# A change to a kernel

A Trainium2 kernel in raw Bass. Each change is traced through the code before it is run; then its result is given, and at the end why.

## The inputs

The reference program's inputs, by name, type and shape:

~~~text
x: float32 [64, 64, 128]
ctx_1024: float32 [64, 64, 128]
mask_Bx1x1xS2_bf1: bool [64, 1, 1, 64]
g_xattn: float32 [2]
g_ffn: float32 [2]
L0_xattn_Wq: float32 [128, 128]
L0_xattn_bq: float32 [128]
L0_xattn_Wqa: float32 [128, 16]
L0_xattn_bqa: float32 [16]
L0_xattn_Wk: float32 [128, 128]
L0_xattn_bk: float32 [128]
L0_xattn_Wka: float32 [128, 16]
L0_xattn_bka: float32 [16]
L0_xattn_Wv: float32 [128, 128]
L0_xattn_bv: float32 [128]
L0_xattn_Wt: float32 [128, 128]
L0_xattn_bt: float32 [128]
L0_xattn_Wp: float32 [128, 128]
L0_xattn_bp: float32 [128]
L0_ffn_W_router: float32 [128, 8]
L0_ffn_b_router: float32 [8]
L0_ffn_W1: float32 [8, 128, 512]
L0_ffn_b1: float32 [8, 512]
L0_ffn_W2: float32 [8, 512, 128]
L0_ffn_b2: float32 [8, 128]
L1_xattn_Wq: float32 [128, 128]
L1_xattn_Wk: float32 [128, 128]
L1_xattn_Wv: float32 [128, 128]
L1_xattn_Wo: float32 [128, 128]
L1_ffn_router_w: float32 [8, 128]
L1_ffn_w1: float32 [8, 128, 512]
L1_ffn_w2: float32 [8, 512, 128]
~~~

## The kernel

This version passes the check below. Parts that the changes do not touch are left out, as marked.

~~~python
from contextlib import ExitStack
import concourse.bass as bass
from concourse import mybir
ALU = mybir.AluOpType
ACT = mybir.ActivationFunctionType
F32 = mybir.dt.float32
F16 = mybir.dt.float16
U32 = mybir.dt.uint32
I32 = mybir.dt.int32
U8 = mybir.dt.uint8
AX = mybir.AxisListType.X
ds = bass.ds
P = 128
D = 128
SEQ = 64
NB = 64
NTOK = NB * SEQ
NT = NTOK // P
CT_TILES = 4
CHUNK = CT_TILES * P
NC = NTOK // CHUNK
NP = NC // 2
# ... lines 23 to 26 left out
E, FF, TOPK = 8, 512, 2
FC = FF // P
SLOTS = NTOK * TOPK
TILE = 256
CAP = NTOK + TILE
ROW16 = 2 * D + 4
# ... lines 33 to 50 left out
def build(nc, A, out):
    ctx = ExitStack()
    with ctx:
        def sb(name, shape, dt=F32):
            return ctx.enter_context(nc.sbuf_tensor(name, shape, dt))
        def sem(name):
            return ctx.enter_context(nc.semaphore(name))
        xs = [nc.dram_tensor(f"xs{l}", [XS_ROWS, ROW16 // 2], U32).ap() for l in range(2)]
        ys = [nc.dram_tensor(f"ys{l}", [Y_ROWS, D], F32).ap() for l in range(2)]
        qk_dram = [nc.dram_tensor(n, [NC, QK_ROWS, HG, CHUNK], F16).ap() for n in ("q_parts", "k_parts")]
        nmax_dram = nc.dram_tensor("max_rows", [2, HG, HG, HG * CHUNK], F16).ap()
        mask_dram = nc.dram_tensor("mask_row", [NT, P], F16).ap()
        X = sb("X", [P, NT, D + E])
        XN = sb("XN", [P, NT, D])
# ... lines 65 to 78 left out
        ident16 = sb("ident16", [P, P], F16)
        tri16 = sb("tri16", [P, P], F16)
        ones16 = sb("ones16", [P, P], F16)
# ... lines 82 to 86 left out
        id_tok = sb("id_tok", [P, NT, TOPK], U32)
        id_pad = sb("id_pad", [P, 2 * E, 2], U32)
# ... lines 89 to 102 left out
        oh = sb("oh", [P, TOPK, NT, E])
        sel16 = sb("sel16", [P, NT, E], F16)
        cum16 = sb("cum16", [P, E], F16)
# ... lines 106 to 109 left out
        wgt = sb("wgt", [P, NT, TOPK])
        adr = sb("adr", [P, TOPK, NT])
        adr_i = sb("adr_i", [P, TOPK, NT], U32)
        pack = sb("pack", [P, 2, CT_TILES, TOPK, ROW16], F16)
        turn = sb("turn", [1, XS_LEAD])
        zrow = sb("zrow", [P, ROW16], F16)
# ... lines 116 to 130 left out
        fixadr_i = sb("fixadr_i", [P, E], U32)
        mask_u8 = sb("mask_u8", [NT, P], U8)
        mask_f = sb("mask_f", [NT, P])
        mask16 = sb("mask16", [NT, P], F16)
        mask_bias = sb("mask_bias", [P, NT])
        w1h = sb("w1h", [P, E * FF], F16)
        w1l = sb("w1l", [P, E * FF], F16)
        w2 = sb("w2", [P, E * FF])
        WORK = int(109.5 * 1024)
        work = sb("work", [P, WORK // 4])
        def at(kb, shape, dt=F32):
            size = {F32: 4, U32: 4, F16: 2}[dt]
            n = 1
            for s in shape:
                n *= s
            a = int(kb * 256)
            assert a + n * size // 4 <= WORK // 4, (kb, shape)
            v = work[:, a:a + n * size // 4]
            if dt is not F32:
                v = v.bitcast(dt)
            names = "abcdef"[:len(shape)]
            if len(shape) > 1:
                v = v.rearrange(f"p ({' '.join(names)}) -> p {' '.join(names)}",
                                **{k: s for k, s in zip(names[1:], shape[1:])})
            return v
# ... lines 156 to 184 left out
        padt = at(94, [E, 2, ROW16], F16)
        b2b = at(104, [E * D])
        xin = at(0, [XS_LEAD, 2, ROW16], F16)
        xgT = at(8.25, [2, 2, TILE], F16)
        hid = at(10.25, [2, FC, TILE])
        yrow = at(18.5, [XS_LEAD, 2, D])
        yc = at(44, [4, CT_TILES, TOPK, D])
        fixs = at(104, [7, ROW16], F16)
        qmask = at(0, [2, HG, HG, CHUNK], F16)
        kmask = at(77.5, [2, HG, HG, CHUNK], F16)
        p16 = at(40, [2, 2, 1024], F16)
        q3 = at(32, [2, HG, CHUNK], F16)
        k3 = w2[:, 0:3 * HG * CHUNK // 2].bitcast(F16).rearrange("p (u r n) -> p u r n", u=3, r=HG)
        rmaxq = at(48, [2, CT_TILES, H])
        nmax = at(48.5, [CT_TILES * H])
        nmax16 = at(48.75, [2, CT_TILES * H], F16)
        nmaxT = at(49, [P], F16)
        orec = at(49.25, [32])
        onorm = at(49.5, [2, HP * 2 * DH])
        oT = at(50.5, [2, P])
        v9h = at(68, [2, CT_TILES, H, 2, DH + 1], F16)
        v9l = at(72.5, [2, CT_TILES, H, 2, DH + 1], F16)
# ... lines 207 to 212 stand in the diff
        PF = PS[:, :, :].rearrange("p b n -> p (b n)")
        def banks(b, n):
            return PF[:, b * 512:b * 512 + n]
        w_late = sem("w_late")
        w_in = sem("w_in")
        x_in = [sem(f"x_in{c}") for c in range(NC)]
        pool_step = sem("pool_step")
        consts = sem("consts")
        dve_step = sem("dve_step")
        fold_ps = sem("fold_ps")
        xn_done = sem("xn_done")
        xt_ps, xt_done = sem("xt_ps"), sem("xt_done")
        c_ps, c_done = sem("c_ps"), sem("c_done")
        soft = {k: sem(f"soft_{k}") for k in ("logits", "shifted", "exp", "weights", "wT", "blocks", "pooled",
                                              "pooled_sb", "projected", "head_prod")}
        gsem = {k: sem(f"g_{k}") for k in ("moving", "ps", "sb")}
        v_ps, u_done = sem("v_ps"), sem("u_done")
        att_ps, x1_done = sem("att_ps"), sem("x1_done")
        gates = sem("gates")
        fold_in = sem("fold_in")
        rt = [{k: sem(f"r{l}_{k}") for k in ("xn", "mask", "rank", "rank_read", "ranked", "count", "packed")}
# ... lines 234 to 240 stand in the diff
        fix_read, fix_kept = sem("fix_read"), sem("fix_kept")
        w1_in = [[sem(f"w1_in{l}_{u}") for u in range(2)] for l in range(2)]
        w2_in = sem("w2_in")
        pack_hi, pack_lo = sem("pack_hi"), sem("pack_lo")
        w1_lo = [sem(f"w1_lo{l}") for l in range(2)]
        ff = {k: [sem(f"f_{k}{u}") for u in range(n)] for k, n in
              (("xin", XS_LEAD), ("xT", 2), ("xT_sb", 2), ("up", 2), ("hid", 2), ("y", 2), ("yrow", 2), ("turn", 1),
               ("stored", XS_LEAD), ("biased", 1))}
        rounds = [TILES[l] // XS_LEAD for l in range(2)]
        before = [0, rounds[0]]
        y_in = [sem(f"y_in{u}") for u in range(2)]
        x_ff = [sem(f"x_ff{l}") for l in range(2)]
        xn3, x3t_ps, x3t_sb = sem("xn3"), sem("x3t_ps"), sem("x3t_sb")
        qk_ps, qk_hi, qk_lo = sem("qk_ps"), sem("qk_hi"), sem("qk_lo")
        qk_out = [sem(f"qk_out{u}") for u in range(2)]
        mask_rows, mask_T, mask_sb, mask_out = (sem(f"mask_{k}") for k in ("rows", "T", "sb", "out"))
        blank = sem("blank")
        qk_in = [sem(f"qk_in{u}") for u in range(2)]
# ... lines 259 to 268 left out
        stored = sem("stored")
        YC = (2, 4)
        def y_slot(l, c):
            if l == 0:
                return c % 2, y_in[c % 2], 16 * (c // 2 + 1)
            return c % 4, ff["xin"][c % 4], 32 * (before[1] + rounds[1]) + 16 * (c // 4 + 1)
        block = ctx.enter_context(nc.Block())
        def wait(engine, s, value):
            if not (isinstance(value, int) and value == 0):
                engine.wait_ge(s, value)
        def expert_tiles(engine, l, step):
            for q in range(XS_LEAD):
                step(0, q)
            with engine.Fori(1, TILES[l] // XS_LEAD) as i:
                for q in range(XS_LEAD):
                    step(i, q)
        def tiles(c):
            return slice(c * CT_TILES, (c + 1) * CT_TILES)
        def cols(c):
# ... lines 288 to 304 stand in the diff
        V_BANK, V_PREV = (4, 4, 4, 4, 4, 5, 4, 5), (None, 0, 1, 2, 3, None, 4, 5)
        DE, DEE = D + E, D + 2 * E
        PART_STORES = 3 * 16
        QK_LOADS = 3 + HG
        LEAD = 6
        G0, G1 = -LEAD - 2, NT + 10
        BANK_RANK = (6, 7)
        BANK_Q, BANK_K = (2, 5), (4, 5)
        RANK0, TOTAL0 = 320, 384
        def attended_ps(c):
            return banks(2 * (c % 2), 1024).rearrange("p (b n) -> p b n", b=2)[:, :, 0:2 * DEE]\
                .rearrange("p b (s n) -> p b s n", s=2)
        def by_bank(x):
            return x.rearrange("p (b s) n -> p b s n", b=2)
        def chunk_at(g, lead):
            k, rest = divmod(g - lead, CT_TILES)
            return k if rest == 0 and 0 <= k < NC else None
        def pair_at(g, lead):
            k, rest = divmod(g - lead, 2 * CT_TILES)
            return k if rest == 0 and 0 <= k < NP else None
        @block.gpsimd
        def _(pool):
# ... lines 327 to 352 left out
            g.iota(id_tok[:], [[TOPK * P, NT], [1, TOPK]], base=0, channel_multiplier=TOPK)
# ... lines 354 to 360 left out
            g.tensor_copy(lane[:], lane_i[:]).then_inc(consts, 1)
            g.memset(zrow[:], 0.0).then_inc(zero, 1)
            g.memset(w2blk, 0.0)
            g.memset(g32, 0.0)
            then(g.memset(padt, 0.0))
            pid = padt.bitcast(U32)
            g.tensor_copy(pid[:, :, :, D:D + 1], id_pad[:, E:2 * E, :].unsqueeze(3)).then_inc(consts, 1)
            pool.wait_ge(consts, 2)
            for e in range(2):
                g.dma_start(w1raw[:, e, :], A["w1_0"][e]).then_inc(w1_in[0][e], 16)
            g.dma_start(xs[0][FIX0:FIX0 + E * TILE, :].rearrange("(s u p) n -> p s u n", u=2, p=P),
                        padt.bitcast(U32)).then_inc(spare, 16)
            pool.wait_ge(spare, 16)
            g.tensor_copy(pid[:, :, :, D:D + 1], id_pad[:, 0:E, :].unsqueeze(3)).then_inc(consts, 1)
            def scatter(l, c, parts=range(CT_TILES)):
                pool.wait_ge(rt[l]["packed"], c + 1)
                pool.wait_ge(rt[l]["ranked"], c // 2 + 1)
                for s in parts:
# ... lines 379 to 385 stand in the diff
                    g.tensor_tensor(turn[:, q:q + 1], lane[0:1, :], lane[0:1, :], ALU.mult).then_inc(ff["turn"][0], 1)
                    for u in range(2):
                        g.indirect_dma_start(
                            ys[l], bass.IndirectOffsetOnAxis(xin[:, q, u, :].bitcast(U32)[:, D:D + 1], 0),
                            yrow[:, q, u, :], None).then_inc(ff["stored"][q], 16)
                expert_tiles(pool, l, step)
            pool.wait_ge(fold_in, 4)
            g.tensor_copy(X[:, :, D:DE], bc(crow_lg, 1, NT))
            for e in range(E):
                pool.wait_ge(xn_done, e + 1)
                g.tensor_tensor(X[:, tiles(e), 0:D], X[:, tiles(e), 0:D], bc(crow, 1, CT_TILES), ALU.add).then_inc(x_plus, 1)
                if e < 2:
                    continue
                pool.wait_ge(w1_lo[0], e - 1)
                g.dma_start(w1raw[:, e % 2, :], A["w1_0"][e]).then_inc(w1_in[0][e % 2], 16)
            for c in range(NC):
                scatter(0, c)
            experts(0)
# ... lines 404 to 407 left out
            for step in range(NT + 16):
                if step < NT:
# ... lines 410 to 412 left out
                    g.tensor_tensor(p16[:, step % 2, 1, :], pexp[:, step % 2, :], p16[:, step % 2, 0, :],
                                    ALU.subtract).then_inc(p_lo, 1)
# ... lines 415 to 417 left out
            pool.wait_ge(table, 2)
            for u in range(2):
                pool.wait_ge(scat[1][u], 16 * CT_TILES * TOPK * (NC // 2))
            for q in range(E - 1):
                g.indirect_dma_start(fixs[:, q, :].bitcast(U32), None, xs[1][0:FIX0, :],
                                     bass.IndirectOffsetOnAxis(fixadr_i[:, q:q + 1], 0)).then_inc(fix_read, 16)
            experts(1)
        def load_rows(sp, l, i_tile, q):
            for u in range(2):
                r = sp.value_load(rows_i[0:1, ds(i_tile * 2 + u, 1)], min_val=0, max_val=XS_ROWS - P)
                sp.dma_start(xin[:, q, u, :].bitcast(U32), xs[l][ds(r, P), :]).then_inc(ff["xin"][q], 16)
        def y_rows(l, c):
            return ys[l][c * CHUNK * TOPK:(c + 1) * CHUNK * TOPK, :].rearrange("(s p k) d -> p s (k d)", p=P, k=TOPK)
# ... lines 431 to 434 left out
        def _(sp):
            def parts_store(which, c, parts16, s_):
                for third, part in enumerate(QK_PARTS[which]):
                    rows = qk_dram[which][c, third * 32:(third + 1) * 32]
                    sp.dma_start(rows.rearrange("i r n -> r i n"), parts16[:, part, :]).then_inc(s_, 16)
            for c in range(NC):
                sp.dma_start(X[:, tiles(c), 0:D], x_rows[:, tiles(c), :]).then_inc(x_in[c], 16)
                sp.dma_start(ctx_tok[:, tiles(c), :], c_rows[:, tiles(c), :]).then_inc(x_in[c], 16)
                if c == 1:
                    sp.dma_start(W[:], A["W"].rearrange("w i o -> i w o")).then_inc(w_in, 16)
                    sp.dma_start(wa[:], A["wa"].rearrange("w i o -> i w o")).then_inc(w_in, 16)
                    sp.dma_start(wr[:], A["wr"].rearrange("w i o -> i w o")).then_inc(w_in, 16)
                    sp.dma_start(brb[:], A["br"].partition_broadcast(P)).then_inc(w_in, 16)
                    sp.dma_start(bcol[:], A["bcol"]).then_inc(w_in, 16)
                    sp.dma_start(bacol[:], A["bacol"]).then_inc(w_in, 16)
                    sp.dma_start(bpb[:], A["bp"].partition_broadcast(P)).then_inc(w_in, 16)
                    sp.dma_start(g4[:], A["g"].partition_broadcast(P)).then_inc(w_in, 16)
            sp.dma_start(b1[:], A["b1"]).then_inc(w_late, 16)
            sp.dma_start(b2b, A["b2"].partition_broadcast(P)).then_inc(w_late, 16)
            sp.dma_start(mask_u8[:], A["mask"]).then_inc(w_late, 16)
            sp.dma_start(w2[:].rearrange("p (e c d) -> p e c d", e=E, c=FC),
                         A["w2_0"].rearrange("e (c p) d -> p e c d", p=P)).then_inc(w_late, 16)
            sp.wait_ge(zero, 1)
            for e in range(E):
                sp.dma_start(xs[1][e * CAP:(e + 1) * CAP, :].rearrange("(p m) n -> p m n", p=P),
# ... lines 460 to 477 stand in the diff
                    load_rows(sp, l, i * XS_LEAD + q, q)
                expert_tiles(sp, l, step)
                for q in range(XS_LEAD):
                    sp.wait_ge(ff["stored"][q], STORED * (before[l] + rounds[l]))
            def y_load(l, c):
                slot, s_, _ = y_slot(l, c)
                if c >= YC[l]:
                    sp.wait_ge(x_ff[l], c - YC[l] + 1)
                sp.dma_start(yc[:, slot, :, :, :].rearrange("p s k d -> p s (k d)"), y_rows(l, c)).then_inc(s_, 16)
            experts(0)
            y_load(0, 0)
            y_load(0, 1)
            sp.wait_ge(mask_rows, 1)
            sp.dma_start(mask_dram, mask16[:]).then_inc(mask_out, 16)
            def blocks(dst, which, c, s_):
                for j in range(HG):
                    sp.dma_start(dst[j:QK_ROWS:HG, c % 2, j, :, :], qk_dram[which][c, j:QK_ROWS:HG]).then_inc(s_, 16)
            def load(c):
# ... lines 496 to 505 left out
                row = mask_dram[tiles(c), :].rearrange("s p -> (s p)").unsqueeze(0).unsqueeze(1)
# ... lines 507 to 529 left out
            for c in range(NC):
# ... lines 531 to 533 left out
                elif c % 2 == 0 and c + 5 < NC:
                    y_load(0, c + 4)
                    y_load(0, c + 5)
                sp.wait_ge(qk_lo, NC + c + 1)
                parts_store(0, c, q16[:, c % 2, :, :], qk_out[c % 2])
                if c in (5, 6):
                    sp.wait_ge(qk_out[(c - 5) % 2], PART_STORES * (NC // 2 + 3))
                    if c == 5:
                        sp.wait_ge(mask_out, 16)
                    load(c - 5)
            for u in range(2):
                sp.wait_ge(qk_out[u], PART_STORES * NC)
            for c in range(NC):
                load_blocks(c)
                load_max(c)
                if c + 2 < NC:
                    load(c + 2)
# ... lines 551 to 555 left out
            sp.wait_ge(table, 2)
            sp.wait_ge(fix_read, 16 * (E - 1))
            sp.dma_start(xs[1][FIX0:FIX0 + (E - 1) * P, :].rearrange("(q p) n -> p q n", p=P), fixs.bitcast(U32)).then_inc(fix_kept, 16)
            sp.wait_ge(fix_kept, 16)
            for u in range(2):
                sp.wait_ge(scat[1][u], 16 * CT_TILES * TOPK * (NC // 2))
            experts(1)
            for c in range(NC):
                y_load(1, c)
            sp.wait_ge(stored, 16 * NC)
        @block.tensor
        def _(pe):
# ... lines 568 to 579 left out
            def q_logits(c):
# ... lines 581 to 583 left out
                mm(PS[j:j + 32, 6 + c // 4, :], wqqa, xnT[:, cols(c)]).then_inc(soft["logits"], 1)
            def load(c):
# ... lines 586 to 588 left out
                for s in range(CT_TILES):
                    ins = t.transpose(PS[:, XT_BANK[c], s * P:(s + 1) * P], XN[:, c * CT_TILES + s, :], ident[:])
# ... lines 591 to 608 left out
            def weights_transposed(r, a):
                pe.wait_ge(soft["weights"], 2 * r + a + 1)
# ... lines 611 to 617 left out
            def pool_(r, a):
                src, w = ((XN, wq), (ctx_tok, wk))[r]
# ... lines 620 to 629 left out
            def keys(a):
# ... lines 631 to 641 left out
                ins.then_inc(soft["logits"], 1)
            def values(c):
# ... lines 644 to 658 left out
            def route_rank(l, p):
                pe.wait_ge(rt[l]["mask"], p + 1)
                if p >= 1:
                    pe.wait_ge(rt[l]["rank_read"], p)
                    pe.wait_ge(rt[l]["count"], p)
                t0 = pair(p).start
                for s in range(2 * CT_TILES):
                    o = PS[:, BANK_RANK[l], RANK0 + s * E:RANK0 + (s + 1) * E]
                    mm(o, ones16[:], cum16[:], stop=False)
                    for b in range(s):
                        mm(o, ones16[:], sel16[:, t0 + b, :], start=False, stop=False)
                    ins = mm(o, tri16[:], sel16[:, t0 + s, :], start=False)
                ins.then_inc(rt[l]["rank"], 1)
            def route_total(l):
                pe.wait_ge(rt[l]["count"], NP)
                mm(PS[:, BANK_RANK[l], TOTAL0:TOTAL0 + E], ones16[:], cum16[:]).then_inc(rt[l]["rank"], 1)
            def key_parts(c):
                pe.wait_ge(u_done, NC)
                if c >= 2:
                    pe.wait_ge(qk_lo, c - 1)
                mm(PS[:, BANK_K[c % 2], :], wk1T, ctT[:, cols(c)]).then_inc(qk_ps, 1)
# ... lines 680 to 685 stand in the diff
                elif step == "weights":
                    weights_transposed(m, n)
                elif step == "pool":
                    pool_(m, n)
                elif step == "keys":
                    keys(m)
                elif step == "fold":
                    (fold_transposed, fold_router)[m]()
                elif step == "choose":
                    route_rank(0, m)
                for c in (2 * m, 2 * m + 1):
                    if step == "values":
# ... lines 698 to 704 stand in the diff
                if l == 1:
                    pe.wait_ge(w2_in, 16)
                pe.wait_ge(table, l + 1)
                def gather(i, q):
                    v, m = q % 2, (i + i0) * (XS_LEAD // 2) + q // 2
                    pe.wait_ge(f["xin"][q], (i + i0) * 32 + 32)
                    wait(pe, f["xT_sb"][v], m)
                    o = PS[:, v, 0:TILE].bitcast(F16).rearrange("p (h u n) -> p h u n", h=2, u=2)
                    for u in range(2):
                        for h in range(2):
                            ins = t.transpose(o[:, h, u, :], xin[:, q, u, h * D:(h + 1) * D], ident16[:])
                    ins.then_inc(f["xT"][v], 1)
                def up(i, q, e):
                    v, m = q % 2, (i + i0) * (XS_LEAD // 2) + q // 2
                    pe.wait_ge(f["xT_sb"][v], m + 1)
                    wait(pe, f["hid"][v], m)
                    for c in range(FC):
                        o = PF[:, (2 + 2 * v) * 512 + c * TILE:(2 + 2 * v) * 512 + (c + 1) * TILE]
# ... lines 723 to 736 left out
                def round_(i, first, last):
                    for q in range(XS_LEAD):
                        if q < XS_LEAD - 1:
                            gather(i, q + 1)
                        elif not last:
# ... lines 742 to 745 left out
                        elif not first:
# ... lines 747 to 757 left out
            for c in range(NC):
# ... lines 759 to 761 left out
                for s in range(CT_TILES):
                    ins = t.transpose(PS[:, c % 2, s * P:(s + 1) * P], XN[:, c * CT_TILES + s, :], ident[:])
                ins.then_inc(x3t_ps, 1)
                if c >= 2:
                    pe.wait_ge(qk_lo, NC + c - 1)
# ... lines 767 to 822 left out
            for g in range(G0, G1):
# ... lines 824 to 834 left out
                if k is not None:
                    pe.wait_ge(n_ready, k + 1)
                    before_rank = (g - 15) // 8 + 1
                    if before_rank >= 1:
                        pe.wait_ge(rt[1]["rank_read"], before_rank)
                    t.transpose(PS[:, 7, 0:P // 2].bitcast(F16), nmax16.rearrange("p k n -> p (k n)"), ident16[:])\
# ... lines 841 to 847 left out
                    ins.then_inc(v9_ps, 1)
                k = pair_at(g, 15)
                if k is not None:
                    pe.wait_ge(v9_lo, min(2 * k + 5, NC))
                    route_rank(1, k)
            route_total(1)
            experts(1)
        @block.scalar
        def _(act):
            a = nc.scalar
            act.wait_ge(w_in, 16 * NW)
            a.activation(gt[:], g4[:], ACT.Tanh).then_inc(gates, 1)
            def load(c):
                act.wait_ge(xt_ps, c + 1)
                a.activation(xnT[:, cols(c)], PS[:, XT_BANK[c], :], ACT.Copy).then_inc(xt_done, 1)
                act.wait_ge(c_ps, c + 1)
                a.activation(ctT[:, cols(c)], PS[:, CT_BANK[c], :], ACT.Copy).then_inc(c_done, 1)
            def fold_copied():
                act.wait_ge(fold_ps, 2)
# ... lines 867 to 878 stand in the diff
            for step, m, n in ORDER:
                half = slice(n * 512, (n + 1) * 512)
                if step == "load":
                    load(m)
                elif step == "logits":
                    act.wait_ge(soft["shifted"], 2 * m + n + 1)
                    a.activation(se[:, half], sl[:, half], ACT.Exp, scale=float(DH) ** -0.5).then_inc(soft["exp"], 1)
                elif step == "pool":
                    act.wait_ge(soft["pooled"], 2 * m + n + 1)
                    a.activation(xp[:, half], PS[:, 2 + n, :], ACT.Copy).then_inc(soft["pooled_sb"], 1)
                elif step == "keys":
                    act.wait_ge(gsem["ps"], m + 1)
                    act.wait_ge(consts, 2)
                    a.activation(g32[:, m * NB // 2:(m + 1) * NB // 2, 0:H], PS[:, 2 + m, :].rearrange("p (b h) -> p b h", h=H),
                                 ACT.Copy).then_inc(gsem["sb"], 1)
                elif step == "fold" and m == 0:
                    fold_copied()
                elif step == "keyparts":
                    for c in (2 * m, 2 * m + 1):
                        act.wait_ge(qk_ps, c + 1)
                        act.wait_ge(soft["pooled"], 4)
                        if c >= 2:
                            act.wait_ge(qk_out[c % 2], PART_STORES * (c // 2))
                        a.activation(k16[:, c % 2, 0, :], PS[:, BANK_K[c % 2], :], ACT.Copy).then_inc(qk_hi, 1)
                elif step == "choose":
# ... lines 904 to 906 left out
                elif step == "rows":
                    for c in (2 * m, 2 * m + 1):
                        route_copy(0, c)
            def experts(l):
                f, i0 = ff, before[l]
                act.wait_ge(table, l + 1)
                act.wait_ge(w_late, 16 * NL)
                def step(i, q):
# ... lines 915 to 918 left out
                    if l == 0:
                        e = act.value_load(eidx_i[0:1, l, ds(i * XS_LEAD + q, 1)], min_val=0, max_val=E - 1)
                        for c in range(FC):
                            ins = a.activation(hid[:, v, c, :], PF[:, b * 512 + c * TILE:b * 512 + (c + 1) * TILE],
                                               ACT.Relu, bias=b1[:, ds(e * FC + c, 1)], scale=1 / WSCALE)
                    else:
                        ins = a.activation(hid[:, v, :, :].rearrange("p c n -> p (c n)"), banks(b, 1024),
                                           ACT.Gelu, scale=1 / WSCALE)
# ... lines 927 to 930 left out
            a.activation(mask_bias[:], PS[:, 4, 0:NT], ACT.Copy).then_inc(mask_sb, 1)
            act.wait_ge(ff["stored"][XS_LEAD - 1], STORED * rounds[0])
            def blanked(m, s_):
                a.activation(m.rearrange("p j r n -> p (j r n)").rearrange("p (m n) -> p m n", n=2 * D),
                             bc(zrow[:, 0:2 * D], 1, HG * HG * CHUNK // (2 * D)), ACT.Copy).then_inc(s_, 1)
            blanked(kmask[:, 0, :, :, :], k_blank)
            for c in range(NC):
                if c == 1:
                    blanked(qmask[:, 0, :, :, :], q_blank)
                elif c == 2:
                    blanked(kmask[:, 1, :, :, :], k_blank)
                elif c == 4:
                    blanked(qmask[:, 1, :, :, :], q_blank)
                act.wait_ge(x3t_ps, c + 1)
                a.activation(xnT1[:, c % 2, :], PS[:, c % 2, :], ACT.Copy).then_inc(x3t_sb, 1)
                act.wait_ge(qk_ps, NC + c + 1)
                if c >= 2:
                    act.wait_ge(qk_out[c % 2], PART_STORES * (NC // 2 + c // 2))
                a.activation(q16[:, c % 2, 0, :], PS[:, BANK_Q[c % 2], :], ACT.Copy, scale=QK_SCALE[0])\
                    .then_inc(qk_hi, 1)
            act.wait_ge(mask_sb, 1)
            for g in range(G0, G1):
                T = g
                if 0 <= T < NT:
# ... lines 955 to 961 left out
                    a.activation(p16[:, T % 2, 0, :], pexp[:, T % 2, :], ACT.Copy).then_inc(p_hi, 1)
                T = g - 3
                if 0 <= T < NT:
# ... lines 965 to 967 left out
                    for h2 in range(2):
                        ph = slice(h2 * 64, h2 * 64 + 64)
                        ins = a.activation(oT[ph, T % 2, :].rearrange("p (b q) -> p b q", b=2),
                                           PS[ph, 5, 0:2 * P].rearrange("p (b h q) -> p b h q", b=2, h=2)[:, :, h2, :],
                                           ACT.Copy)
                    ins.then_inc(oT_sb, 1)
                k = chunk_at(g, 3 - LEAD)
                if k is not None:
# ... lines 976 to 978 left out
                    a.activation(nmaxT, PS[:, 7, 0:P // 2].bitcast(F16), ACT.Copy).then_inc(nT_sb, 1)
                k = chunk_at(g, -2)
                if k is not None:
# ... lines 982 to 985 left out
                    for hb in range(2):
                        ph = slice(hb * 64, hb * 64 + 64)
                        ins = a.activation(v9h[ph, k % 2, :, :, hb, 0:DH].rearrange("p s h d -> p (s h) d"),
                                           PS[ph, 7, :].rearrange("p (n d) -> p n d", d=DH), ACT.Copy)
# ... lines 990 to 1001 left out
            for c in range(NC):
                act.wait_ge(x_ff[1], c + 1)
                act.dma_start(out_rows[:, tiles(c), :], X[:, tiles(c), 0:D]).then_inc(stored, 16)
        @block.vector
        def _(dve):
# ... lines 1007 to 1012 left out
            def tt(o, x, y, op):
                return v_.tensor_tensor(o, x, y, op)
            def norm_scale(t):
# ... lines 1016 to 1026 left out
                for _ in range(3):
# ... lines 1028 to 1030 left out
            def norm_rows(t, slot, done):
                for s in range(t.stop - t.start):
                    T = t.start + s
                    ins = v_.tensor_scalar(XN[:, slot + s, :], X[:, T, 0:D], mv[:, T, 0:1], rstd[:, T:T + 1],
                                           ALU.subtract, ALU.mult)
# ... lines 1036 to 1041 left out
            def split_w1(l, raw, e):
# ... lines 1043 to 1045 left out
                v_.scalar_tensor_tensor(out=w1l[:, o], in0=raw[:, e % 2, :], scalar=WSCALE, in1=w1h[:, o],
                                        op0=ALU.mult, op1=ALU.subtract).then_inc(w1_lo[l], 1)
            def load(c):
# ... lines 1049 to 1053 left out
                if c == 0:
# ... lines 1055 to 1057 left out
                    v_.tensor_scalar(centre, ident[:], 1 / D, None, ALU.subtract)
# ... lines 1059 to 1078 left out
            def shift(r, a):
# ... lines 1080 to 1082 left out
                if r == 0:
                    dve.wait_ge(soft["logits"], 4 * (a + 1))
                    dve.wait_ge(fold_in, 3)
                    link(v_.tensor_scalar(sl[:, half], PS[:, 6 + a, :], qb[:, 0:1], None, ALU.add))
                else:
                    dve.wait_ge(soft["logits"], NC + a + 1)
# ... lines 1089 to 1091 left out
                tt(g3, g3, bc(mx, 2, SEQ), ALU.subtract).then_inc(soft["shifted"], 1)
            def weights(r, a):
# ... lines 1094 to 1098 left out
                tt(e3, e3, bc(srec[:, g_], 2, SEQ), ALU.mult).then_inc(soft["weights"], 1)
# ... lines 1100 to 1108 left out
            def heads(r, a):
# ... lines 1110 to 1130 left out
            def residual(c):
                dve.wait_ge(att_ps, c + 1)
                dve.wait_ge(x_plus, c + 1)
                x, xl, o = by_bank(X[:, tiles(c), :]), X[:, tiles(c), D:DE], attended_ps(c)
                tt(by_bank(lpart[:]), o[:, :, :, DE:DEE], by_bank(bc(std[:, tiles(c)], 2, E)), ALU.mult)
# ... lines 1136 to 1138 left out
            def route_rows_normed(l, p):
                if l == 1 and p >= 2:
                    dve.wait_ge(pack_hi, NC + 2 * (p - 1))
                norm_rows(pair(p), slots(l, 2 * p).start, rt[l]["xn"])
# ... lines 1143 to 1147 left out
            def route_choose(l, p):
# ... lines 1149 to 1157 left out
                link(v_.scalar_tensor_tensor(out=b_, in0=oh[:, 0, t, :], scalar=-BIG, in1=L, op0=ALU.mult, op1=ALU.add))
                link(v_.tensor_reduce(rmax[:, 2, t], b_, AX, ALU.max))
                tt(wdif[:, t], rmax[:, 2, t], rmax[:, 0, t], ALU.subtract).then_inc(gap, 1)
                link(tt(a_, b_, bc(rmax[:, 2, t], 2, E), ALU.is_equal))
                link(tt(a_, a_, rv, ALU.mult))
                link(v_.tensor_reduce(rmax[:, 3, t], a_, AX, ALU.max))
                link(tt(oh[:, 1, t, :], a_, bc(rmax[:, 3, t], 2, E), ALU.is_equal))
                tt(sel16[:, t, :], oh[:, 0, t, :], oh[:, 1, t, :], ALU.add).then_inc(rt[l]["mask"], 1)
            def route_rows(l, p):
                t = pair(p)
                a_, b2 = rtmp[:, 0, :, :], rtmp[:, 1:3, :, :]
                dve.wait_ge(rt[l]["rank"], p + 1)
                tt(a_, PS[:, BANK_RANK[l], RANK0:RANK0 + 2 * CT_TILES * E].rearrange("p (s e) -> p s e", e=E),
                   bc(expert_row[:], 1, 2 * CT_TILES), ALU.add).then_inc(rt[l]["rank_read"], 1)
                v_.tensor_reduce(csum[:], sel16[:, t, :].rearrange("p s e -> p e s"), AX, ALU.add)
                dve.wait_ge(rt[l]["rank_read"], p + 1)
                link(tt(b2, oh[:, :, t, :], bc(a_, 1, TOPK), ALU.mult))
                link(v_.tensor_reduce(adr[:, :, t], b2, AX, ALU.add))
# ... lines 1176 to 1186 stand in the diff
                dve.wait_ge(gap_exp, l * NP + p + 1)
                link(v_.tensor_scalar(wden[:, t], wexp[:, t], 1.0, None, ALU.add))
                link(v_.reciprocal(wden[:, t], wden[:, t]))
                g_ = gt[:, 2 + l:3 + l]
                v_.tensor_scalar(wgt[:, t, 0], wden[:, t], g_, None, ALU.mult)
                link(v_.scalar_tensor_tensor(out=wgt[:, t, 1], in0=wden[:, t], scalar=g_, in1=wexp[:, t], op0=ALU.mult, op1=ALU.mult))
            def route_table(l):
                nl = SLOTS // P if l == 1 else 2 * TILES[0]
                dve.wait_ge(rt[l]["rank"], NP + 1)
                link(v_.tensor_copy(cnt[:], PS[:, BANK_RANK[l], TOTAL0:TOTAL0 + E]))
                if l == 0:
                    link(v_.tensor_scalar(cnt_s[:], cnt[:], float(TILE - 1), None, ALU.add))
                    link(v_.tensor_copy(cnt_i[:], cnt_s[:]))
                    link(v_.tensor_scalar(cnt_i[:], cnt_i[:], 8, 8, ALU.arith_shift_right, ALU.logical_shift_left))
                    link(v_.tensor_copy(cnt_s[:], cnt_i[:]))
                    link(tt(tail_f[:], cnt[:], expert_row[:], ALU.add))
                    v_.tensor_copy(tail_i[:], tail_f[:])
                else:
                    link(v_.tensor_copy(cnt_s[:], cnt[:]))
                link(v_.tensor_tensor_scan(incl[:], onesE[:], cnt_s[:], 0.0, ALU.mult, ALU.add))
                link(v_.tensor_scalar(jump[:], cnt_s[:], -1.0, float(CAP), ALU.mult, ALU.add))
                pos, row, er, B = pos128[:, 0:nl], row_f[:, 0:nl], er_f[:, 0:nl], big1[:, 0:nl, :]
                def count(B, at_, o_er, o_row, m):
                    link(tt(B, bc(incl[:], 1, m), bc(at_, 2, E), ALU.is_le))
                    if o_er is not None:
                        link(v_.tensor_reduce(o_er, B, AX, ALU.add))
                    if o_row is not None:
                        link(tt(B, B, bc(jump[:], 1, m), ALU.mult))
                        link(v_.tensor_reduce(o_row, B, AX, ALU.add))
                        link(tt(o_row, o_row, at_, ALU.add))
                count(B, pos, er, row, nl)
                if l == 0:
                    link(v_.tensor_scalar(fx_f[:, 0, 0:nl], er, float(E - 1), None, ALU.min))
                    v_.tensor_copy(eidx_i[:, 0, :], fx_f[:, 0, 0:nl].rearrange("p (j u) -> p j u", u=2)[:, :, 0])
                else:
                    last, er2, alt = fx_f[:, 0, 0:nl], fx_f[:, 1, 0:nl], fx_f[:, 2, 0:nl]
                    link(v_.tensor_scalar(last, pos, float(P - 1), None, ALU.add))
                    count(B, last, er2, None, nl)
                    link(tt(er2, er2, er, ALU.is_gt))
                    link(v_.tensor_scalar(alt, er, float(P), float(FIX0), ALU.mult, ALU.add))
                    link(tt(alt, alt, row, ALU.subtract))
                    link(tt(alt, alt, er2, ALU.mult))
                    link(tt(row, row, alt, ALU.add))
                    link(v_.tensor_copy(fixp_i[:], incl[:]))
                    link(v_.tensor_scalar(fixp_i[:], fixp_i[:], 7, 7, ALU.arith_shift_right, ALU.logical_shift_left))
                    link(v_.tensor_copy(fixp[:, 0, :], fixp_i[:]))
                    link(v_.tensor_scalar(fixp[:, 1, :], fixp[:, 0, :], float(SLOTS - P), lane[:, 0:1], ALU.min, ALU.add))
                    count(B[:, 0:E, :], fixp[:, 1, :], None, fixp[:, 2, :], E)
                    v_.tensor_copy(fixadr_i[:], fixp[:, 2, :])
                v_.tensor_copy(rows_i[:, 0:nl], row).then_inc(table, 1)
            for step, m, a in ORDER:
                if step == "load":
                    load(m)
                elif step == "logits":
                    shift(m, a)
                elif step == "weights":
                    weights(m, a)
                elif step == "pool":
                    weight_blocks(m, a)
                elif step == "heads":
                    heads(m, a)
                elif step == "keys":
                    key_bias(m)
                elif step == "split":
# ... lines 1251 to 1256 stand in the diff
                    for c in (2 * m, 2 * m + 1):
                        dve.wait_ge(qk_hi, c + 1)
                        tt(k16[:, c % 2, 1, :], PS[:, BANK_K[c % 2], :], k16[:, c % 2, 0, :], ALU.subtract)\
                            .then_inc(qk_lo, 1)
                elif step == "choose":
                    route_lg(0, m)
                    route_choose(0, m)
                    route_rows_normed(0, m)
                elif step == "rows":
                    route_weights(0, m)
                    for c in (2 * m, 2 * m + 1):
                        route_pack(0, c)
                    route_rows(0, m)
                for c in (2 * m, 2 * m + 1):
                    if step == "scale":
# ... lines 1272 to 1278 stand in the diff
                                        scalar=QK_SCALE[0], in1=q16[:, c % 2, 0, :],
                                        op0=ALU.mult, op1=ALU.subtract).then_inc(qk_lo, 1)
            def experts(l):
                f, i0 = ff, before[l]
                def parts(i, q):
                    v, m = q % 2, (i + i0) * (XS_LEAD // 2) + q // 2
                    dve.wait_ge(f["xT"][v], m + 1)
                    wait(dve, f["up"][v], m)
                    v_.tensor_copy(xgT[:, v, :, :].rearrange("p h n -> p (h n)"), PS[:, v, 0:TILE].bitcast(F16))\
                        .then_inc(f["xT_sb"][v], 1)
                def result(i, q):
                    v, m = q % 2, (i + i0) * (XS_LEAD // 2) + q // 2
                    dve.wait_ge(f["y"][v], m + 1)
                    if not (isinstance(i, int) and i + i0 == 0):
                        dve.wait_ge(f["turn"][0], (i + i0 - 1) * XS_LEAD + q + 1)
                        dve.wait_ge(f["stored"][q], (i + i0) * STORED)
                    y = PS[:, 6 + v, 0:2 * D].rearrange("p (u d) -> p u d", u=2)
                    if l == 0:
# ... lines 1297 to 1304 left out
                def round_(i, first, last):
                    for q in range(XS_LEAD):
                        if q < XS_LEAD - 1:
                            parts(i, q + 1)
                        elif not last:
# ... lines 1310 to 1312 left out
                        elif not first:
# ... lines 1314 to 1321 left out
            def combine(l, c):
                slot, s_, value = y_slot(l, c)
                dve.wait_ge(s_, value)
                x = X[:, tiles(c), 0:D]
# ... lines 1326 to 1348 left out
            parts_of_projection(NC - 2)
            parts_of_projection(NC - 1)
            dve.wait_ge(qk_ps, 2 * NC)
            tt(X[:, :, D:DE], PS[:, 7, 0:NT * E].rearrange("p (t e) -> p t e", e=E), bc(std[:], 2, E), ALU.mult)
            for g in range(G0, G1):
# ... lines 1354 to 1370 left out
                if 0 <= T < NT:
# ... lines 1372 to 1375 left out
                    if s == CT_TILES - 1:
# ... lines 1377 to 1383 left out
                        tt(nmax16[:, 1, :], nmax, nmax16[:, 0, :], ALU.subtract).then_inc(n_ready, 1)
                k = chunk_at(g, -2)
                if k is not None:
                    dve.wait_ge(v9_sb, k + 1)
                    for hb in range(2):
                        ph = slice(hb * 64, hb * 64 + 64)
                        v9 = [v[ph, k % 2, :, :, hb, 0:DH].rearrange("p s h d -> p (s h) d") for v in (v9h, v9l)]
                        ins = tt(v9[1], PS[ph, 7, :].rearrange("p (n d) -> p n d", d=DH), v9[0], ALU.subtract)
# ... lines 1392 to 1412 left out
                if k == 0:
                    for u in range(2):
                        dve.wait_ge(qk_out[u], PART_STORES * NC)
                if k is not None:
                    split_w1(1, w1raw1, k)
            route_table(1)
            experts(1)
            for c in range(NC):
# ... lines 1421 to 1461 left out
~~~

## The check

Each version is built for the chip and then run in the instruction-level simulator with its race detector on. The run must end, and the outputs must be finite and agree with the reference within bounds. A version can fail by a data race, a semaphore race, a deadlock, NaN or inf, wrong values, a read of memory that it has not written, or a refusal by the build. The simulator fills memory that was never written with NaN and refuses most reads of bytes that still belong to an earlier tile.

## Change 1, to the kernel above

~~~diff
--- before.py
+++ after.py
@@ -207,6 +207,7 @@
         xnT1 = at(40, [2, CHUNK])
         q16 = w1l[:, 0:4 * CHUNK].rearrange("p (u h n) -> p u h n", u=2, h=2)
         k16 = at(0, [2, 2, CHUNK], F16)
+        pack_more = at(4, [2, CT_TILES, TOPK, ROW16], F16)
         w1raw1 = w2[:, 3 * HG * CHUNK // 2:3 * HG * CHUNK // 2 + 2 * FF].rearrange("p (u n) -> p u n", u=2)
         pexp = XN[:, NT // 2:NT, :].rearrange("p (u t) d -> p u (t d)", u=2)
         PS = ctx.enter_context(nc.psum_tensor("PS", [P, 8, 512], F32))
@@ -234,7 +235,7 @@
               for l in range(2)]
         table, gap, gap_exp = (sem(f"r_{k}") for k in ("table", "gap", "exp"))
         x_plus = sem("x_plus")
-        scat = [[sem(f"scat{l}_{u}") for u in range(2)] for l in range(2)]
+        scat = [[sem(f"scat{l}_{u}") for u in range((4, 2)[l])] for l in range(2)]
         tails = sem("tails")
         zero, filled = sem("zero"), sem("filled")
         spare = sem("spare")
@@ -288,17 +289,21 @@
             return slice(c * CHUNK, (c + 1) * CHUNK)
         def pair(p):
             return slice(2 * p * CT_TILES, (2 * p + 2) * CT_TILES)
+        def pack_of(l, c):
+            return (pack_more if l == 0 and c % 4 >= 2 else pack)[:, c % 2, :, :, :]
+        def pack_ahead(l):
+            return 4 if l == 0 else 2
         def slots(l, c):
             return tiles(c if l == 0 else c % 4)
         NL = 4
         NW = 8
         ORDER = [s_.split() for s_ in (
-            "load 0/load 1/fold 0/load 2/fold 1/load 3/logits 0 0/load 4/weights 0 0/load 5/pool 0 0/split 0/load 6/load 7/heads 0 0/"
-            "logits 0 1/split 1/keys 0/weights 0 1/split 2/pool 0 1/logits 1 0/split 3/weights 1 0/split 4/pool 1 0/"
-            "heads 0 1/split 5/keys 1/split 6/heads 1 0/logits 1 1/values 0/scale 0/attend 0/add 0/values 1/split 7/"
-            "weights 1 1/scale 1/pool 1 1/route 0/attend 1/choose 0/heads 1 1/add 1/rows 0/values 2/scale 2/attend 2/"
-            "values 3/route 1/add 2/choose 1/scale 3/attend 3/rows 1/route 2/add 3/choose 2/keyparts 0/rows 2/route 3/"
-            "keyparts 1/choose 3/keyparts 2/rows 3/keyparts 3").split("/")]
+            "load 0/load 1/fold 0/load 2/fold 1/load 3/logits 0 0/load 4/weights 0 0/load 5/pool 0 0/split 0/load 6/load 7/"
+            "heads 0 0/logits 0 1/split 1/keys 0/weights 0 1/split 2/pool 0 1/logits 1 0/weights 1 0/split 3/pool 1 0/"
+            "heads 0 1/keys 1/split 4/heads 1 0/logits 1 1/values 0/scale 0/attend 0/add 0/values 1/split 5/weights 1 1/"
+            "scale 1/pool 1 1/route 0/attend 1/choose 0/heads 1 1/values 2/add 1/rows 0/scale 2/attend 2/split 6/route 1/"
+            "choose 1/values 3/add 2/rows 1/scale 3/attend 3/split 7/route 2/choose 2/add 3/rows 2/keyparts 0/route 3/"
+            "choose 3/keyparts 1/rows 3/table 0/keyparts 2/keyparts 3").split("/")]
         ORDER = [(s_[0], int(s_[1]), int(s_[-1])) for s_ in ORDER]
         XT_BANK, XT_PREV = (0, 1, 0, 1, 1, 5, 1, 5), (None, None, 0, 1, 3, None, 4, 5)
         CT_BANK, CT_PREV = (2, 3, 2, 3, 3, 3, 3, 3), (None, None, 0, 1, 3, 4, 5, 6)
@@ -379,7 +384,8 @@
                     for k in range(TOPK):
                         T = c * CT_TILES + s
                         g.indirect_dma_start(xs[l], bass.IndirectOffsetOnAxis(adr_i[:, k, T:T + 1], 0),
-                                             pack[:, c % 2, s, k, :].bitcast(U32), None).then_inc(scat[l][c % 2], 16)
+                                             pack_of(l, c)[:, s, k, :].bitcast(U32), None)\
+                            .then_inc(scat[l][c % pack_ahead(l)], 16)
             def experts(l):
                 def step(i, q):
                     pool.wait_ge(ff["yrow"][q % 2], (i + before[l]) * (XS_LEAD // 2) + q // 2 + 1)
@@ -460,18 +466,22 @@
                              bc(zrow[:].bitcast(U32), 1, CAP // P)).then_inc(filled, 16)
             sp.dma_start(nmax_dram.rearrange("t j b n -> (t j b n)").rearrange("(p m n) -> p m n", p=P, m=2),
                          bc(zrow[:, 0:D * 2], 1, 2)).then_inc(filled, 16)
-            for c in range(NC):
+            def keys_stored(c):
                 sp.wait_ge(qk_lo, c + 1)
                 parts_store(1, c, k16[:, c % 2, :, :], qk_out[c % 2])
+            for c in range(NC // 2):
+                keys_stored(c)
             sp.wait_ge(table, 1)
             sp.wait_ge(consts, 3)
             for e in range(E):
                 r = sp.value_load(tail_i[0:1, e:e + 1], min_val=0, max_val=XS_ROWS - TILE)
                 sp.dma_start(xs[0][ds(r, TILE), :].rearrange("(u p) n -> p u n", p=P), padt[:, e, :, :].bitcast(U32)).then_inc(tails, 16)
+            for c in range(NC // 2, NC):
+                keys_stored(c)
             sp.wait_ge(tails, 16 * E)
             sp.wait_ge(spare, 16)
-            for u in range(2):
-                sp.wait_ge(scat[0][u], 16 * CT_TILES * TOPK * (NC // 2))
+            for u in range(4):
+                sp.wait_ge(scat[0][u], 16 * CT_TILES * TOPK * (NC // 4))
             def experts(l):
                 def step(i, q):
                     wait(sp, ff["stored"][q], (i + before[l]) * STORED)
@@ -680,6 +690,8 @@
             for step, m, n in ORDER:
                 if step == "load":
                     load(m)
+                elif step == "table":
+                    route_total(0)
                 elif step == "keyparts":
                     key_parts(2 * m)
                     key_parts(2 * m + 1)
@@ -698,7 +710,6 @@
                         values(c)
                     elif step == "attend":
                         attended(c)
-            route_total(0)
             def experts(l):
                 f, i0 = ff, before[l]
                 pe.wait_ge(w1_lo[l], E)
@@ -867,12 +878,12 @@
                 a.activation(foldT.rearrange("p i d -> p (i d)"), PS[:, 4, :], ACT.Copy).then_inc(gates, 1)
             def route_high(l, c):
                 act.wait_ge(rt[l]["xn"], c + 1)
-                if c >= 2:
-                    act.wait_ge(scat[l][c % 2], 16 * CT_TILES * TOPK * (c // 2))
-                a.activation(pack[:, c % 2, :, 0, 0:D], XN[:, slots(l, c), :], ACT.Copy).then_inc(pack_hi, 1)
+                if c >= pack_ahead(l):
+                    act.wait_ge(scat[l][c % pack_ahead(l)], 16 * CT_TILES * TOPK * (c // pack_ahead(l)))
+                a.activation(pack_of(l, c)[:, :, 0, 0:D], XN[:, slots(l, c), :], ACT.Copy).then_inc(pack_hi, 1)
             def route_copy(l, c):
                 act.wait_ge(pack_lo, l * NC + c + 1)
-                a.activation(pack[:, c % 2, :, 1, 0:2 * D], pack[:, c % 2, :, 0, 0:2 * D], ACT.Copy).then_inc(rt[l]["packed"], 1)
+                a.activation(pack_of(l, c)[:, :, 1, 0:2 * D], pack_of(l, c)[:, :, 0, 0:2 * D], ACT.Copy).then_inc(rt[l]["packed"], 1)
             def route_exp(l, p):
                 act.wait_ge(gap, l * NP + p + 1)
                 a.activation(wexp[:, pair(p)], wdif[:, pair(p)], ACT.Exp).then_inc(gap_exp, 1)
@@ -1176,11 +1187,11 @@
                 v_.tensor_copy(adr_i[:, :, t], adr[:, :, t]).then_inc(rt[l]["ranked"], 1)
                 tt(cum16[:], cum16[:], csum[:], ALU.add).then_inc(rt[l]["count"], 1)
             def route_pack(l, c):
-                t, u = tiles(c), c % 2
+                t, pk = tiles(c), pack_of(l, c)
                 dve.wait_ge(pack_hi, l * NC + c + 1)
-                v_.tensor_copy(pack.bitcast(U32)[:, u, :, :, D], id_tok[:, t, :])
-                v_.tensor_copy(pack.bitcast(F32)[:, u, :, :, D + 1], wgt[:, t, :])
-                tt(pack[:, u, :, 0, D:2 * D], XN[:, slots(l, c), :], pack[:, u, :, 0, 0:D], ALU.subtract)\
+                v_.tensor_copy(pk.bitcast(U32)[:, :, :, D], id_tok[:, t, :])
+                v_.tensor_copy(pk.bitcast(F32)[:, :, :, D + 1], wgt[:, t, :])
+                tt(pk[:, :, 0, D:2 * D], XN[:, slots(l, c), :], pk[:, :, 0, 0:D], ALU.subtract)\
                     .then_inc(pack_lo, 1)
             def route_weights(l, p):
                 t = pair(p)
@@ -1251,6 +1262,8 @@
                     split_w1(0, w1raw, m)
                 elif step == "fold" and m == 1:
                     fold_logits()
+                elif step == "table":
+                    route_table(0)
                 elif step == "route":
                     norm_scale(pair(m))
                 elif step == "keyparts":
@@ -1272,7 +1285,6 @@
                         scaled_values(c)
                     elif step == "add":
                         residual(c)
-            route_table(0)
             def parts_of_projection(c):
                 dve.wait_ge(qk_hi, NC + c + 1)
                 v_.scalar_tensor_tensor(out=q16[:, c % 2, 1, :], in0=PS[:, BANK_Q[c % 2], :],
~~~

### Trace

1. The diff, in order.
- Layout: `pack_more = at(4, [2, CT_TILES, TOPK, ROW16], F16)`, a new view in `work`.
- Semaphores: `scat[0]` grows from 2 to 4, `scat[1]` keeps 2.
- Helpers `pack_of` and `pack_ahead`; `ORDER` reshuffled, with a new step `table 0` between `rows 3` and `keyparts 2`.
- Pool scatter: source `pack_of(l, c)`, semaphore `scat[l][c % pack_ahead(l)]`.
- SP: key stores split into chunks 0..3 before the tails and 4..7 after them; the final scatter wait covers 4 semaphores.
- PE: `route_total(0)` moves into `ORDER`.
- ACT: `route_high` and `route_copy` use `pack_of`.
- DVE: `route_pack` uses `pk`; `route_table(0)` moves into `ORDER`.

2. Space and operands. `pack_more` is 2*4*2*260*2 = 8320 bytes, so KiB 4 to 12.125 of 109.5. `k16` is 2*2*512*2 = 4096 bytes, KiB 0 to 4, so the two abut. `pk.bitcast(U32)` has row steps 520 and 260 halves, both even, and slot offset 2080 halves, also even. Index D = 128 is word 128 of 130. The operands are legal. The earlier tenants of KiB 4 to 12.125 stand in lines 156 to 184, left out, so they cannot be judged.

3. Do the four pack slots get reused too early? Chunks 0,1 use `pack[0]`, `pack[1]`; 2,3 use `pack_more`; chunk 4 returns to `pack[0]` after `scat[0][0] >= 128`, which is chunk 0's 8 scatters of 16. Chunk 6 waits for `scat[0][2] >= 128`, chunk 2's. The scatter of chunk 4 needs `packed >= 5`, which follows ACT's own wait, so its increments cannot meet that wait. DVE writes `pk` after `pack_hi`. For l = 1, `pack_ahead` gives 2, as before. Every byte of a scattered row is written: 0:D by ACT, D:2D and the two trailing words by DVE, copy 1 by `route_copy`. Closed by `c % pack_ahead(l)` in both places.

4. Can the new `ORDER` deadlock?
- PE `choose 1` needs `rank_read >= 1` and `count >= 1`, from `rows 0`, earlier. `choose 2` follows `rows 1`; `choose 3` follows `rows 2`; `table 0` needs `count >= 4`, from `rows 3`.
- `route m` follows `add m` for m = 0..3.
- `values 3` (`V_PREV` 4 and 5) follows `scale 2`; `key_parts` needs `u_done >= 8`, and `scale 3` precedes `keyparts 0`.
- Pool's weight loop at e = 7 waits for `w1_lo[0] >= 6`, splits 0..5. Split 5 stands before `weights 1 1`, well before ACT in `choose 2` waits for chunk 0's scatter.
- Split 7 needs the load of e = 7, issued after that wait. `add 3` needs `x_plus >= 8`, hence `w1_lo >= 5`; splits 0..7 come first.

No cycle in the printed lines.

5. SP against ACT in `keyparts`. SP stores chunks 0..3, then waits `table >= 1`. ACT at chunk 4 needs `qk_out[0] >= 96`, from chunks 0 and 2, both stored before the table wait. Chunk 5 needs 96 on `qk_out[1]`, from chunks 1 and 3. Chunk 6 needs 144, with chunk 4's store, which follows the tails. DVE passes `table 0` before `keyparts 2`, so SP gets through. This closes without a cycle.

6. `route_total(0)` writes bank 6, columns 384 to 391, after `count >= 4`; DVE has by then read all four ranks, since `count` follows `rank_read` in DVE's program. The key projections use banks 4 and 5. There is no bank clash in the printed code. Whether `route_table`'s scratch shares bytes with `ctT` or `wk1T` lies in left-out lines.

7. What did the old position of the key stores provide? `k16` occupies KiB 0 to 4, and `xin = at(0, [XS_LEAD, 2, ROW16], F16)` begins at the same byte. Chunk 6's store reads `k16[:, 0]`, KiB 0 to 2; chunk 7's reads `k16[:, 1]`, KiB 2 to 4. `load_rows` for q = 0 writes bytes 0 to 1039, q = 1 the next 1040. Which wait stands between the store's read and the load's write?

8. The old SP order is stores 0..7, then eight tails, then `sp.wait_ge(tails, 16 * E)`, then `experts(0)`. The tails move 128 partitions from the same SP queue, so they run on all 16 engines. The Trainium skill's DMA page states that within one queue of one engine, when a later descriptor completes, an earlier one has finished reading. The awaited tails therefore covered the reads of all key stores.

9. The new SP order is stores 0..3, tails, stores 4..7, wait `tails`, wait `spare`, wait `scat[0][0..3]`, then `load_rows`. The tails were issued before stores 4..7 and tell nothing of them. `spare` is one early Pool DMA. `scat[0][u] >= 256` counts Pool's scatters, which depend on `packed` and `ranked`, never on `qk_out`.

10. Does `qk_out` reach SP by another path? ACT's waits in `keyparts` go to c = 7: `qk_out[1] >= 144`, three stores of that parity, chunks 1, 3 and 5. Chunks 6 and 7 are not awaited. The first later waits are ACT's in the q projection, at c = 2 onward, after `ff["stored"]`, and SP's after `experts(0)`. The first trip of `expert_tiles` has i = 0, so `wait(sp, ff["stored"][q], 0)` emits nothing. The store of chunk 6 and the load for q = 0 are thus two SP DMAs on the same SBUF bytes, a read then a write, with no completion wait between.

11. Does the shared queue order them? The DMA page of the Trainium skill says descriptors only start in order and are pipelined, and nothing orders DMAs across the 16 engines, so one engine may write `xin` bytes that another has yet to read for the store. The ordering an author has is the completion semaphore. The kernel itself waits on `fix_kept` and `qk_out` between dependent SP DMAs. The finding stands, independent of data; a checker that took one queue as fully ordered would miss it.

12. Remaining place: tails against scatters still in flight. Tail rows start at e*CAP + cnt and the scattered rows end before that; CAP = NTOK + TILE keeps the tail inside its expert. Disjoint. The `pack_more` reads end before `xin`, `xgT` and `hid` are written, by the four `scat[0]` waits.

13. Weighing: slots, semaphore counts and step order hold. The moved tails take away the only completion that covered the last key stores' reads of `k16`. Expected first failure: a data race between `parts_store(1, 6, ...)` reading `k16` and `load_rows` writing `xin`. The remaining doubt is how strictly same-queue DMAs are judged, and the unseen tenants of KiB 4 to 12.125, whose conflict would also be a race.

Verdict before the run: it fails with a data race (chance of passing: 36 in 100).

### Result

The version failed with a data race.

~~~text
RaceCondition: Single-core race (core 0)
WRITE(work) without proper synchronization with prior op READ(work) that updates qk_out0 to 176, but this WRITE only waited on qk_out0 >= 144. Both are SDMA packets (numbered per (queue, engine) ring, over the whole run, in the order their producers registered them): prior is packets on HWDGE queue of SP (qSPDynamicHW) engines 0,1,2,3 (#64 on engine 0); current is packets on HWDGE queue of SP (qSPDynamicHW) engines 0,1,2,3,4,5,6,7,8,9,10,11,12,13,14,15 (#69 on engine 0): the two DMAs spray these bytes over their engines differently (or the simulator does not know which engine moves which byte  [cut]
Prior Instruction I-1185 :  SP DMACopy out=[dt.float16@k_parts_set+1245184:[[512, 4], [2048, 32], [1, 512]]] in=[dt.float16@work_set:[[56064, 128], [1, 1], [1, 512]]] queue=qSPDynamicHW mode=Copy oob_is_err=True cce_op=AluOpType.bypass single_packet=False ant_dge_precooked=False  update:S[qk_out0]+=16
Current Instruction I-1210 :  SP DMACopy out=[dt.uint32@work_set:[[28032, 128], [1, 130]], R64[SP_bcreg0_lo:SP_bcreg0_hi]] in=[dt.uint32@xs0_set:R[SP_tmp_1208][[130, 128], [1, 130]], R64[SP_bcreg0_lo:SP_bcreg0_hi]] queue=qSPDynamicHW mode=Copy oob_is_err=True cce_op=AluOpType.bypass single_packet=False ant_dge_precooked=True  update:S[f_xin0]+=16
~~~

## Trying a fix

Step 10: chunk 6's second `parts_store` read raises `qk_out0` to 176; the q = 0 `load_rows` write knows only 144. Moving chunks 4..7 behind the tails set it off. SP must await 192 on both `qk_out` semaphores before `experts(0)`, covering chunk 7 and keeping the early tails.

~~~diff
--- before.py
+++ after.py
@@ -479,4 +479,6 @@
             for c in range(NC // 2, NC):
                 keys_stored(c)
+            for u in range(2):
+                sp.wait_ge(qk_out[u], PART_STORES * (NC // 2))
             sp.wait_ge(tails, 16 * E)
             sp.wait_ge(spare, 16)
~~~

Four stores per parity at 48 each give exactly 192, all issued before the new waits, so the count is reachable. The query stores raise these semaphores only after them. Every `xin` load then follows all reads of `k16`. The remaining risk is a later fault hidden by this one; the early table and the earlier tenants under `pack_more` already ran without a report before this load. Chance of passing: 88 in 100.

The patched version passed the check.

The run confirms that 192 on both `qk_out` semaphores before the loads cures the race in the simulator; the patched version was not run on a chip. Nothing the change set out to do is taken back; the loads give up only an overlap with the last key stores. The forecast's words on the earlier tenants under `pack_more` guess at left-out lines, and that they "already ran" is not shown. The printed code shows no second place to mend.

## Why change 1 failed

The DMA page of the Trainium skill gives the rule: a later descriptor's completion shows earlier reads finished only within one engine's queue, and nothing orders DMAs across engines. Before the change the awaited tails, issued after the key stores on SP's queue and spread over all 16 engines, covered those reads. The moved stores had no such cover, so a chip could store corrupted keys (not run).

The trace in hindsight. The forecast of a data race was right. Steps 8 and 10 decided it and hold, and step 13 named the reported pair. Step 9 goes too far where it says that the scatters never depend on `qk_out`: `keyparts 1` stands before `rows 3`, so ACT waits for `qk_out` at 48 on both parities before it packs chunks 6 and 7. That covers only the stores of chunks 0 and 1, so the finding stands.

Step 4 relied in part on the left-out ACT lines of `choose`; steps 2 and 6 said that they could not see the earlier tenants of `work` or the scratch of `route_table`. The result settles step 13's doubt about same-queue DMAs: the checker objects when the two spray over different engines. The patched version keeps `pack_more`, the new `ORDER` and `table 0`, so the check has nothing against them; for the chip that settles nothing.

To carry over. When DMAs are moved behind another group on the same queue, check whether that group's awaited completion was what covered their SBUF reads, and make sure that something still covers them before the bytes are overwritten, such as a full-count wait on their own semaphore or an awaited later DMA on every ring that they use.
